# A change to a kernel

A Trainium2 kernel in raw Bass. Each change is traced through the code before it is run; then its result is given, and at the end why.

## The inputs

From the reference program:

~~~python
kernel_name = 'mk_adaln_d1_jaxref_r4_6c6e47'
_drawn_inputs = setup_inputs
def setup_inputs(seed: int=0):
    np.random.seed(seed)
    _w = jnp.asarray
    def _L0_attn_setup():
        import jax, jax.numpy as jnp
        import numpy as np
        D_MODEL = 256
        N_HEADS = 16
        HEAD_DIM = D_MODEL // N_HEADS
        NEG_INF = jnp.float32(-1e+30)
        def _alibi_causal_mask(S, dtype):
            q = jnp.arange(S)[:, None]
            k = jnp.arange(S)[None, :]
            return jnp.where(k <= q, -(q - k).astype(dtype), NEG_INF)
        key = jax.random.key(seed)
        ks = jax.random.split(key, 5)
        B, S, D = (4, 512, D_MODEL)
        scale = 1.0 / np.sqrt(D)
        x = jax.random.normal(ks[0], (B, S, D), dtype=jnp.float32)
        w_qkv = jax.random.normal(ks[1], (3 * D, D), dtype=jnp.float32) * scale
        b_qkv = jnp.zeros((3 * D,), dtype=jnp.float32)
        w_out = jax.random.normal(ks[2], (D, D), dtype=jnp.float32) * scale
        b_out = jnp.zeros((D,), dtype=jnp.float32)
        return {'x': x, 'w_qkv': w_qkv, 'b_qkv': b_qkv, 'w_out': w_out, 'b_out': b_out}
    _L0_attn_in = _L0_attn_setup()
    def _L0_ffn_setup():
        import jax, jax.numpy as jnp
        import numpy as np
        TOP_P = 0.3
        key = jax.random.key(seed)
        k1, k2, k3, k4 = jax.random.split(key, 4)
        B, S, D, H, E = (4, 1024, 256, 256, 8)
        x = jax.random.normal(k1, (B, S, D), dtype=jnp.float32)
        gate_W = jax.random.normal(k2, (E, D), dtype=jnp.float32) / np.float32(np.sqrt(D))
        expert_W = jax.random.normal(k3, (E, H, D), dtype=jnp.float32) / np.float32(np.sqrt(D))
        out_W = jax.random.normal(k4, (D, H), dtype=jnp.float32) / np.float32(np.sqrt(H))
        return {'x': x, 'gate_W': gate_W, 'expert_W': expert_W, 'out_W': out_W}
    _L0_ffn_in = _L0_ffn_setup()
    _L0_c = _w((lambda *s: np.random.randn(*s).astype(np.float32) * 0.05)(32, 256))
    _L0_wmod = _w((lambda *s: np.random.randn(*s).astype(np.float32) * 0.05)(256, 6 * 256) * 256 ** (-0.5))
    _d = {'L0_attn_x': _L0_attn_in['x'], 'L0_attn_w_qkv': _L0_attn_in['w_qkv'], 'L0_attn_b_qkv': _L0_attn_in['b_qkv'], 'L0_attn_w_out': _L0_attn_in['w_out'], 'L0_attn_b_out': _L0_attn_in['b_out'], 'L0_ffn_gate_W': _L0_ffn_in['gate_W'], 'L0_ffn_expert_W': _L0_ffn_in['expert_W'], 'L0_ffn_out_W': _L0_ffn_in['out_W'], 'L0_c': _L0_c, 'L0_wmod': _L0_wmod}
    _x0 = _d['L0_attn_x']
    _d['L0_attn_x'] = jax.random.normal(jax.random.fold_in(jax.random.key(seed), 1), (32, 512, 256), dtype=_x0.dtype)
    del _x0
    return _d
def setup_inputs(seed=0):
    import zlib
    import numpy as np
    out = dict(_drawn_inputs(seed))
    spreads = {'L0_attn_b_qkv': (0.0, 0.294), 'L0_attn_b_out': (0.0, 0.32)}
    factors = {}
    for name, (base, spread) in spreads.items():
        noise = np.random.default_rng([zlib.crc32(name.encode()), seed]).standard_normal(out[name].shape)
        drawn = base * np.exp(spread * noise) if base else spread * noise
        out[name] = jnp.asarray(drawn.astype(out[name].dtype))
    for name, factor in factors.items():
        out[name] = (out[name] * factor).astype(out[name].dtype)
    return out
~~~

## The kernel

This version passes the check below. Parts that the changes do not touch are left out, as marked.

~~~python
from contextlib import ExitStack
import numpy as np
import concourse.bass as bass
from concourse import mybir
F32 = mybir.dt.float32
F16 = mybir.dt.float16
BF16 = mybir.dt.bfloat16
ALU = mybir.AluOpType
ACT = mybir.ActivationFunctionType
AX = mybir.AxisListType
P = 128
WS = 16.0
FS = 4 * WS * WS
QONE = 64.0
EPS = 1e-5
TOP_P = 0.3
SLOTS = 16
PE_AT = {
    0: [(0, "out", 0, -2), (3, "ta", 0, 1)],
    1: [(0, "out", 1, -2), (3, "mt", 1, 0)],
    2: [(0, "ta", 1, 1), (2, "pv", 3, -1)],
    3: [],
# ... lines 23 to 35 left out
BANK = {("ta", 0): 1, ("ta", 1): 0, ("mt", 1): 1, ("qk", 0): 1, ("qk", 1): 0, ("t2", 0): 1, ("t2", 1): 0,
# ... lines 37 to 39 left out
ACT_AT = {
# ... lines 41 to 56 left out
DVE_AT = {
# ... lines 58 to 63 left out
    7: [(3, "bn_a", 0, 2), (3, "bn_a", 1, 2), (3, "rmax", 3, 0)],
    8: [(0, "qk_lo", 2, 1), (0, "zs", 0, -2)],
    10: [(0, "qk_lo", 3, 1), (1, "bn_a", 2, 2), (2, "zs", 1, -2), (2, "bn_a", 3, 2)],
    11: [(0, "ag_a", 0, 2)],
    12: [(3, "zs", 2, -2)],
    13: [(1, "zs", 3, -2), (1, "rmax", 0, 1)],
}
POOL_AT = {
# ... lines 72 to 77 left out
SP_AT = {
# ... lines 79 to 87 left out
C_LOADS, M_LOADS, W_LOADS = 2, 2, 9
SILU, SILU_T, MOD, GAIN, WO_P, OW_T, WEIGHTS, ROWS = 3, 5, 9, 16, 18, 21, 31, 37
PE_SILU_T, PE_MOD, PE_TURNED, PE_MOE = 1, 2, 3, 4
HALF = 64
PARTS = 48
MX_ROWS = 49
ST_ROWS = 50
STACK_DMAS = 4
NEG = -1e30
def build(nc, x, w_qkv, b_qkv, w_out, b_out, gate_w, expert_w, out_w, cond, wmod,
          ident_d, mask_d, kaug_d, qaug_d, out):
    NB, S, D = x.shape
    H, HD = 16, 16
    QT = S // P
    DC = D // P
    E = gate_w.shape[0]
    HP = H // 2
    assert (S, D, QT, DC) == (512, 256, 4, 2) and E == 8
    ctx = ExitStack()
    with ctx:
        def sb(name, shape, dt):
            return ctx.enter_context(nc.sbuf_tensor(name, shape, dt))
        def sem(name):
            return ctx.enter_context(nc.semaphore(name))
        def dram(name, shape, dt):
            return nc.dram_tensor(name, shape, dt, kind="Internal").ap()
        ps = ctx.enter_context(nc.psum_tensor("ps", [P, 8, 512], F32))
        ST, MX, MISC = 0, 3, 6
# ... lines 116 to 126 left out
        bv = sb("bv", [P, DC], F32)
        modT = sb("modT", [P, NB, 8], F32)
        qs = sb("qs", [P, HP, S], F16)
        kz = sb("kz", [P, HP, S], F16)
# ... lines 131 to 169 left out
        hl_c = sb("hl_c", [P, DC, S], F16)
        gmax = sb("gmax", [P, QT], F32)
        gsub = sb("gsub", [P, QT, E], F32)
        gexp = sb("gexp", [P, QT, E], F32)
# ... lines 174 to 180 left out
        z0 = sb("z0", [P, QT, D], F32)
        zs = sb("zs", [P, QT, D], F32)
        zg = sb("zg", [P, QT, D], F32)
        res = sb("res", [P, QT, D], F32)
        neg_half = sb("neg_half", [P, QT], F32)
        spare = prob[:].rearrange("p a b -> p (a b)")
        taken = [0]
        def lend(rows, *dims):
            size = int(np.prod(dims))
            got = spare[0:rows, taken[0]:taken[0] + size]
            taken[0] += size
            if len(dims) == 2:
                got = got.rearrange("p (a b) -> p a b", a=dims[0])
            if len(dims) == 3:
                got = got.rearrange("p (a b c) -> p a b c", a=dims[0], b=dims[1])
            return got
# ... lines 197 to 212 left out
        def sm(name):
            if name not in s:
                s[name] = sem(name)
            return s[name]
# ... lines 217 to 229 left out
        def wait(eng, name, value):
            if value > 0:
                eng.wait_ge(s[name], value)
        READ = {"ta": ("hha_ready", 2), "qk": ("qk_lo", 4), "mt": ("nm_ready", 4), "t2": ("hhc_ready", 2),
                "gate": ("gate_step", 8), "moe": ("zs_ready", 4), "v": ("v_evicted", 2), "out": ("ot_ready", 2),
                "pv": ("ou_ready", 4)}
        def live(b):
            return 0 <= b < NB
        def iterations(eng, one, first=-2):
            for i in range(first, NB + 2):
                one(i)
        early = ("load_a", "bn_a", "ag_a", "norm_a")
        def play(i, t, table, steps, part=None):
            for place in range(4):
                for at, name, n, off in table.get(t, []):
                    if at == place and live(i + off) and not (name in early and i + off == 0):
                        steps[name](i + off, n)
                if part is not None and place < 3:
                    part(i, t, place)
        SIDE = [(t, name, n, off) for t in range(SLOTS) for at, name, n, off in sorted(PE_AT.get(t, []), key=lambda x: x[0])]
        def before(name, n, b):
            at = [k for k, x in enumerate(SIDE) if x[1:3] == (name, n)][0]
            i = b - SIDE[at][3]
            for back in range(1, 3 * len(SIDE)):
                laps, k = divmod(at - back, len(SIDE))
                _, other, m, off = SIDE[k]
                if BANK[other, m] == BANK[name, n] and live(i + off + laps):
                    return other, m, i + off + laps
            return None
        def max_at(i, t):
            return (i + 1, t - 8) if t >= 8 else (i, t + 8)
        CHUNK = [[(0, 0, 1), (1, 1, 1), (2, 2, 1), (3, 3, 1)], [(0, 1, 3), (2, 3, 1)], [(1, 2, 2)]]
        PCOL = {0: 4 * P, 1: 8 * P, 2: 7 * P}
        BLOCKS = [4, 4, 2]
        MX_AT = [(0, 5), (11, 1), (7, 1)]
        MOVES = [6, 2, 2]
        ROWS_AT = [[(0, 0, 1, 0), (1, 1, 1, 1), (2, 2, 1, 2), (3, 3, 1, 3)], [(3, 0, 3, 1), (2, 1, 1, 0)],
                   [(1, 0, 1, 0), (2, 0, 1, 1)]]
        def mask_key(u):
            return mk[:, u * P:(u + 1) * P]
        EYE = mk[:, 4 * P:4 * P + 4 * HALF]
        @block.sync
        def _(sp):
            def ld(name, dst, src, **kw):
                sp.dma_start(dst, src, **kw).then_inc(s[name], 16)
# ... lines 275 to 293 left out
            def load_a(b, _):
                wait(sp, "xna_ready", b * QT)
                sp.dma_start(xa[:], x[b].rearrange("(t p) d -> p t d", p=P)).then_inc(s["xa_loaded"], 16)
            def store_qk(b, n):
                wait(sp, "qk_lo", b * 4 + n + 1)
                for g in (n // 2 * 2, n // 2 * 2 + 1):
                    wait(sp, f"stack_loaded{g}", b * STACK_DMAS * 16)
                both = 1 - n % 2
                sp.dma_start(qk_d[n % 2, n // 2, :, both:both + 2, :], qk_st[:, n % 2]).then_inc(
                    s[f"qk_stored{n}"], 16)
                sp.dma_start(qk_d[n % 2, n // 2, :, 2 * (n % 2), :], qk_st[:, n % 2, 0]).then_inc(s[f"qk_stored{n}"], 16)
            def load_stack(b, g):
                c, at = g // 2, 64 * (g % 2)
                wait(sp, f"qk_stored{2 * c}", (b + 1) * 32)
                wait(sp, f"qk_stored{2 * c + 1}", (b + 1) * 32)
                wait(sp, "st_ready", b * 48 - 48 + 12 * (g + 1))
                done = s[f"stack_loaded{g}"]
                pr = slice(2 * g, 2 * g + 2)
                src = qk_d[:, c, at:at + 64].rearrange("k (a j r) l t -> k a j (r l) t", a=2, j=2)
                for j in range(2):
                    rows = slice(HALF * j, HALF * j + PARTS)
                    sp.dma_start(qs[rows, pr, :], src[0, :, j].rearrange("a r t -> r a t")).then_inc(done, 16)
                    sp.dma_start(kz[rows, pr, :], src[1, :, j].rearrange("a r t -> r a t")).then_inc(done, 16)
            def load_aug(b, g):
                wait(sp, "nm_ready", b * 4 + g + 1)
                sp.dma_start(qs[MX_ROWS::HALF, 2 * g:2 * g + 2, :].rearrange("j a (t q) -> j (a t) q", t=QT),
                             negm[:]).then_inc(s["aug_loaded"], 16)
            def store_ou(b, g):
                wait(sp, "ou_ready", b * 4 + g + 1)
                wait(sp, "oc_loaded", b * 16)
                wait(sp, "zc_loaded", b * 16)
                sp.dma_start(ou_d[P * g:P * (g + 1), :], ou[:, g, :]).then_inc(s["ou_stored"], 16)
            def load_z(b, _):
                wait(sp, "ou_stored", (b + 1) * 64)
                wait(sp, "zr_ready", b)
                sp.dma_start(zc[:], ou_d.rearrange("(h r) (u t) -> h r u t", r=32, u=4)[:, 16]).then_inc(
                    s["zc_loaded"], 16)
            def load_o(b, _):
                wait(sp, "ou_stored", (b + 1) * 64)
                wait(sp, "om_ready", b * 2)
                src = ou_d.rearrange("(h r) t -> r h t", r=32)[0:HD]
                sp.dma_start(oc[:].rearrange("p c t -> p (c t)"), src).then_inc(s["oc_loaded"], 16)
            def store_rz(b, _):
                wait(sp, "zr_ready", b + 1)
                wait(sp, "rz_loaded", b * 16)
                sp.dma_start(rz_d.rearrange("h (u t) -> (h u) t", u=4), zr[:]).then_inc(s["rz_stored"], 16)
            def load_rz(b, _):
                wait(sp, "rz_stored", (b + 1) * 16)
                wait(sp, "om_ready", b * 2)
                src = rz_d.rearrange("(o h) t -> o h t", o=1).broadcast_to([HD, H, S])
                sp.dma_start(rz[:].rearrange("p c t -> p (c t)"), src).then_inc(s["rz_loaded"], 16)
            def load_c(b, _):
                wait(sp, "xg_ready", b)
                sp.dma_start(xc[:], x[b].rearrange("(t p) d -> p t d", p=P)).then_inc(s["xc_loaded"], 16)
            def load_ga(b, _):
                wait(sp, "ot_ready", b * 2)
                wait(sp, "rows_stored", 16)
                src = rows_d[b:b + 1, 0:2 * D].rearrange("o (k d) -> o k d", k=2).broadcast_to([P, 2, D])
                sp.dma_start(ga_bc[:], src).then_inc(s["ga_loaded"], 16)
            def load_gb(b, _):
                wait(sp, "zg_ready", b * 2)
                wait(sp, "rows_stored", 16)
                sp.dma_start(gb_bc[:], rows_d[b:b + 1, 2 * D:3 * D].broadcast_to([P, D])).then_inc(
                    s["gb_loaded"], 16)
            def store_res(b, _):
                wait(sp, "res_ready", (b + 1) * 2)
                sp.dma_start(out[b].rearrange("(t p) d -> p t d", p=P), res[:]).then_inc(s["res_stored"], 16)
            steps = dict(load_stack=load_stack, store_ou=store_ou, load_gb=load_gb, load_aug=load_aug, load_c=load_c,
                         store_qk=store_qk, load_a=load_a, load_z=load_z, load_o=load_o, load_ga=load_ga, store_rz=store_rz,
                         load_rz=load_rz, store_res=store_res)
            def one(i):
                for t in range(SLOTS):
                    if (i, t) == (-2, 1):
                        wait(sp, "set_dve", ROWS)
                        sp.dma_start(rows_d, mrow).then_inc(s["rows_stored"], 16)
                    play(i, t, SP_AT, steps)
# ... lines 370 to 372 left out
        def _(pe):
            mm = nc.tensor.matmul
            def turn(n, src, rows=P):
                return nc.tensor.transpose(ps[:, n // 4, (n % 4) * P:(n % 4) * P + rows], src, ident[0:rows, 0:rows])
            pe.wait_ge(s["ld_c"], C_LOADS * 16)
            pe.wait_ge(s["set_dve"], SILU)
# ... lines 379 to 383 left out
            for n, part in enumerate((1, 0, 4, 3)):
                for c in range(DC):
                    for k in range(DC):
                        col = part * D + c * P
                        mm(ps[:, 6, (2 * n + c) * NB:(2 * n + c + 1) * NB], wm_nat[:, k, col:col + P],
                           c_silu_t[:, k, :], start=(k == 0), stop=(k == DC - 1))
            for n, part in enumerate((2, 5)):
                for k in range(DC):
                    x_ = mm(ps[0:NB, 7, n * D:(n + 1) * D], c_silu_t[:, k, :],
                            wm_nat[:, k, part * D:(part + 1) * D], start=(k == 0), stop=(k == DC - 1))
            x_.then_inc(s["set_pe"], 1)
# ... lines 395 to 410 left out
            def experts():
                pe.wait_ge(s["set_dve"], WEIGHTS)
                for c in range(DC):
                    for e in range(2):
                        for k in range(DC):
                            mm(ps[:, ST + c, e * D:(e + 1) * D], ex_nat[:, e, k, c * P:(c + 1) * P],
                               ow_t[:, k, :], start=(k == 0), stop=(k == DC - 1))
                for c in range(DC):
                    x_ = mm(ps[0:NB, ST + 2, 0:D], bv_rep[:, c, :], wo_f[:, c, :], start=(c == 0), stop=(c == DC - 1))
                x_.then_inc(s["set_pe"], 1)
            def products(dst, pairs):
                for n, (a, b) in enumerate(pairs):
                    x_ = mm(dst, a, b, start=(n == 0), stop=(n == len(pairs) - 1))
                return x_
            def to(name, n, b):
                prev = before(name, n, b)
                if prev is not None:
                    pname, pn, pb = prev
                    rd, per = READ[pname]
                    wait(pe, rd, pb * per + (2 if pname == "gate" else pn + 1))
                return ps[:, MISC + BANK[name, n], :]
            def ta(b, n):
                dst = to("ta", n, b)
                wait(pe, "xna_ready", (b + 1) * QT)
                for t in range(QT):
                    x_ = nc.tensor.transpose(dst[:, t * P:(t + 1) * P], xn_a[:, t, n * P:(n + 1) * P], ident[:])
                x_.then_inc(s["ta_ready"], 1)
            def t2(b, n):
                dst = to("t2", n, b)
                wait(pe, "xnc_ready", (b + 1) * QT)
                for t in range(QT):
                    x_ = nc.tensor.transpose(dst[:, t * P:(t + 1) * P], xn_c[:, t, n * P:(n + 1) * P], ident[:])
                x_.then_inc(s["t2_ready"], 1)
            def qk(b, n):
                dst = to("qk", n, b)
                wait(pe, "hla_ready", (b + 1) * 2)
                col = (n % 2) * D + (n // 2) * P
                w = slice(col, col + P)
                pairs = []
                for c in range(DC):
                    pairs += [(wqkv_hi[:, c, w], hh_a[:, c, :]), (wqkv_hi[:, c, w], hl_a[:, c, :]),
                              (wqkv_lo[:, c, w], hh_a[:, c, :])]
                products(dst, pairs).then_inc(s["qk_ready"], 1)
            def v_(b, n):
                dst = to("v", n, b)
                wait(pe, "hla_ready", (b + 1) * 2)
                for u in range(2):
                    t = slice((2 * n + u) * P, (2 * n + u + 1) * P)
                    pairs = []
                    for c in range(DC):
                        pairs += [(hh_a[:, c, t], wqkv_hi[:, c, 2 * D:]), (hh_a[:, c, t], wqkv_lo[:, c, 2 * D:]),
                                  (hl_a[:, c, t], wqkv_hi[:, c, 2 * D:])]
                    x_ = products(dst[:, u * D:(u + 1) * D], pairs)
                x_.then_inc(s["v_ready"], 1)
            def mt(b, n):
                dst = to("mt", n, b)
                wait(pe, "mxt_ready", b * 4 + n + 1)
                nc.tensor.transpose(dst[0:16, 0:P], mxt[:, n, :], ident[:]).then_inc(s["mt_ready"], 1)
            def out_(b, n):
                dst = to("out", n, b)
                wait(pe, "ol_ready", (b + 1) * 2)
                for u in range(2):
                    t = slice((2 * n + u) * P, (2 * n + u + 1) * P)
                    pairs = []
                    for c in range(DC):
                        pairs += [(oh[:, c, t], wo_hi[:, c, :]), (oh[:, c, t], wo_lo[:, c, :]),
                                  (ol[:, c, t], wo_hi[:, c, :])]
                    x_ = products(dst[:, u * D:(u + 1) * D], pairs)
                x_.then_inc(s["out_ready"], 1)
            def gate(b, _):
                dst = to("gate", 0, b)
                wait(pe, "hlc_ready", (b + 1) * 2)
                for u in range(QT):
                    t = slice(u * P, (u + 1) * P)
                    pairs = []
                    for c in range(DC):
                        pairs += [(hh_c[:, c, t], gw_hi[:, c, :]), (hh_c[:, c, t], gw_lo[:, c, :]),
                                  (hl_c[:, c, t], gw_hi[:, c, :])]
                    x_ = products(dst[:, u * E:(u + 1) * E], pairs)
                x_.then_inc(s["gate_ready"], 1)
            def moe(b, n):
                dst = to("moe", n, b)
                wait(pe, "hlc_ready", (b + 1) * 2)
                t = slice(n * P, (n + 1) * P)
                pairs = []
                for c in range(DC):
                    pairs += [(hh_c[:, c, t], moe_hi[:, c, :]), (hh_c[:, c, t], moe_lo[:, c, :]),
                              (hl_c[:, c, t], moe_hi[:, c, :])]
                products(dst, pairs).then_inc(s["moe_ready"], 1)
            def score(b, h, n, m):
                rows = slice(HALF * (h % 2), HALF * (h % 2) + ST_ROWS)
                half = slice(HALF * (h % 2), HALF * (h % 2) + HALF)
                bank = ps[:, ST + n, :]
                if n == 0 and m < 2:
                    x_ = mm(bank.rearrange("p (t k) -> p t k", t=QT)[:, :, HALF * m:HALF * m + HALF], mask_key(2 + m)[half],
# ... lines 506 to 513 left out
            def row_score(b, pos, h, n, m):
                rows = slice(HALF * (h % 2), HALF * (h % 2) + MX_ROWS)
                half = slice(HALF * (h % 2), HALF * (h % 2) + HALF)
                bank = ps[:, MX + n, :]
                if n == 0 and m < 2:
                    x_ = mm(bank.rearrange("p (t k) -> p t k", t=QT)[:, :, HALF * m:HALF * m + HALF], mask_key(m)[half],
# ... lines 520 to 559 left out
            def one(i):
                if i == 0:
                    pe.wait_ge(s["set_dve"], ROWS)
                for t in range(SLOTS):
                    if (i, t) == (-1, 1):
                        experts()
                    play(i, t, PE_AT, steps, both)
            iterations(pe, one)
        @block.scalar
        def _(act):
# ... lines 570 to 573 left out
            def exp(b, h, n):
                if n == 0 and h % 4 == 0:
                    wait(act, "pv_done", b * 4 + h // 4 - 1)
                wait(act, "st_ready", b * 48 + 3 * h + n + 1)
                at, w = [(0, 512), (512, 512), (1024, 256)][n]
                nc.scalar.activation(prob[:, h % 8, at:at + w], ps[:, ST + n, 0:w], ACT.Exp,
                                     scale=1.0 / FS).then_inc(s["exp_done"], 1)
            def turned(name, ready, mod, hf, hh, hf_sem, hh_sem, hl_sem, users):
                def full(b, n):
                    wait(act, ready, b * 2 + n + 1)
                    wait(act, hl_sem, b * 2)
                    nc.scalar.activation(hf[:, n, :], ps[:, MISC + BANK[name, n], :], ACT.Identity,
                                         bias=modT[:, b, mod + 2 + n:mod + 3 + n],
                                         scale=modT[:, b, mod + n:mod + n + 1]).then_inc(s[hf_sem], 1)
                def high(b, n):
                    wait(act, ready, b * 2 + n + 1)
                    for user, per in users:
                        wait(act, user, b * per)
                    nc.scalar.activation(hh[:, n, :], ps[:, MISC + BANK[name, n], :], ACT.Identity,
                                         bias=modT[:, b, mod + 2 + n:mod + 3 + n],
                                         scale=modT[:, b, mod + n:mod + n + 1]).then_inc(s[hh_sem], 1)
                return full, high
            def qk_hi(b, n):
                wait(act, "qk_ready", b * 4 + n + 1)
                k = n % 2
                if n >= 2:
                    wait(act, f"qk_stored{n - 2}", (b + 1) * 32)
                else:
                    wait(act, f"qk_stored{n + 2}", b * 32)
                nc.scalar.activation(qk_st[:, k, 0, :], ps[:, MISC + BANK["qk", n], :], ACT.Identity,
                                     bias=bqk[:, 2 * k + n // 2:2 * k + n // 2 + 1]).then_inc(s["qk_hi"], 1)
            def vst_(b, n):
                wait(act, "v_ready", b * 2 + n + 1)
                wait(act, "va_ready", b * 4)
                nc.scalar.activation(vst[:, 2 * n:2 * n + 2, :],
                                     ps[:, MISC + BANK["v", n], :].rearrange("p (u d) -> p u d", u=2),
                                     ACT.Copy, scale=1.0 / WS).then_inc(s["v_evicted"], 1)
            def negm_(b, n):
                wait(act, "mt_ready", b * 4 + n + 1)
                wait(act, "aug_loaded", (b * 4 + n) * 16)
                nc.scalar.activation(negm[:], ps[0:16, MISC + BANK["mt", n], 0:P], ACT.Copy,
                                     scale=-1.0 / FS).then_inc(s["nm_ready"], 1)
            def z0_(b, n):
                wait(act, "moe_ready", b * 4 + n + 1)
                wait(act, "scl_ready", b + 1)
                wait(act, "zs_ready", b * 4)
                nc.scalar.activation(z0[:, n, :], ps[:, MISC + BANK["moe", n], 0:D], ACT.Copy,
                                     scale=scl[:, 0, n:n + 1]).then_inc(s["z0_ready"], 1)
            def sums_out(b, g):
                wait(act, "pv_done", b * 4 + g + 1)
                if g == 0:
                    wait(act, "ou_stored", b * 64)
                nc.scalar.activation(ou[:, g, :], ps[:, MISC + BANK["pv", g], :], ACT.Copy).then_inc(s["ou_ready"], 1)
            def gate_exp(b, _):
                wait(act, "gate_step", b * 8 + 2)
                wait(act, "gate_step", b * 8)
                nc.scalar.activation(gexp[:], gsub[:], ACT.Exp, scale=1.0 / WS).then_inc(s["gate_exp"], 1)
            def o_hi(b, c):
                wait(act, "om_ready", b * 2 + c + 1)
                wait(act, "out_ready", b * 2)
                wait(act, "ol_ready", b * 2)
                nc.scalar.activation(oh[:, c, :], om[:, c, :], ACT.Copy).then_inc(s["oh_ready"], 1)
            def one(i):
                if i == 0:
                    act.wait_ge(s["set_dve"], ROWS)
                    act.wait_ge(s["rows_stored"], 16)
                for t in range(SLOTS):
                    if (i, t) == (-1, 1):
                        act.wait_ge(s["set_dve"], WEIGHTS)
                        act.wait_ge(s["ld_w"], W_LOADS * 16)
                    play(i, t, ACT_AT, steps, lambda i, t, n: live(i) and exp(i, t, n))
            hf_a_, hh_a_ = turned("ta", "ta_ready", 0, hf_a, hh_a, "hfa_ready", "hha_ready", "hla_ready",
                                  [("v_ready", 2), ("qk_ready", 4)])
            hf_c_, hh_c_ = turned("t2", "t2_ready", 4, hf_c, hh_c, "hfc_ready", "hhc_ready", "hlc_ready",
                                  [("moe_ready", 4), ("gate_ready", 1)])
            steps = dict(hf_a=hf_a_, hh_a=hh_a_, hf_c=hf_c_, hh_c=hh_c_, qk_hi=qk_hi, vst=vst_, negm=negm_, z0=z0_,
                         ou=sums_out, gate_exp=gate_exp, oh=o_hi)
            iterations(act, one)
        @block.vector
        def _(dve):
            v = nc.vector
            k = [0]
            def step(ins):
                k[0] += 1
                ins.then_inc(s["set_dve"], 1)
                dve.wait_ge(s["set_dve"], k[0])
            def stats(xt, st, loaded, per, name, norm):
                def one_tile(b, t):
                    wait(dve, loaded, (b + 1) * 16 if per == 16 else b * 2 + t // 2 + 1)
                    wait(dve, norm, b * QT)
                    v.bn_stats(st[:, t, :], xt[:, t, :]).then_inc(s[name], 1)
                return one_tile
            def aggregate(st, mv, ve, nm, names, norm, rs):
                s_st, s_ag, s_rdy = names
                def whole(b, _):
                    wait(dve, norm, b * QT)
                    wait(dve, s_st, (b + 1) * QT)
                    for t in range(QT):
                        v.bn_aggr(mv[:, t, :], st[:, t, :]).then_inc(s[s_ag], 1)
                    wait(dve, s_ag, (b + 1) * QT)
                    wait(dve, rs, b)
                    v.tensor_scalar(ve[:], mv[:, :, 1], EPS, None, ALU.add).then_inc(s[s_rdy], 1)
                    v.tensor_scalar(nm[:], mv[:, :, 0], -1.0, None, ALU.mult).then_inc(s[s_rdy], 1)
                return whole
            def qk_lo(b, n):
                wait(dve, "qk_hi", b * 4 + n + 1)
                kk = n % 2
                v.scalar_tensor_tensor(qk_st[:, kk, 1, :], ps[:, MISC + BANK["qk", n], :],
                                       bqk[:, 2 * kk + n // 2:2 * kk + n // 2 + 1], qk_st[:, kk, 0, :], ALU.add,
                                       ALU.subtract).then_inc(s["qk_lo"], 1)
            def ot_(b, n):
                wait(dve, "out_ready", b * 2 + n + 1)
                wait(dve, "ga_loaded", (b + 1) * 16)
                wait(dve, "x1_ready", b * 2)
                v.tensor_tensor(ot[:, 2 * n:2 * n + 2, :], ps[:, MISC + BANK["out", n], :].rearrange("p (u d) -> p u d", u=2),
                                ga_bc[:, 0:1, :].broadcast_to([P, 2, D]), ALU.mult).then_inc(s["ot_ready"], 1)
            def zs_(b, n):
                wait(dve, "z0_ready", b * 4 + n + 1)
                wait(dve, "zg_ready", b * 2)
                v.scalar_tensor_tensor(zs[:, n, :], ps[:, MISC + BANK["moe", n], D:2 * D], scl[:, 1, n:n + 1], z0[:, n, :],
                                       ALU.mult, ALU.add).then_inc(s["zs_ready"], 1)
            def did(b, m):
                wait(dve, "gate_step", b * 8 + m)
            def spread8(a):
                return a[:].rearrange("p (t o) -> p t o", o=1).broadcast_to([P, QT, E])
            def gate_max(b, _):
                lg = ps[:, MISC + BANK["gate", 0], 0:QT * E].rearrange("p (t e) -> p t e", t=QT)
                wait(dve, "gate_ready", b + 1)
                v.tensor_reduce(gmax[:], lg, AX.X, ALU.max).then_inc(s["gate_step"], 1)
                did(b, 1)
                v.tensor_tensor(gsub[:], lg, spread8(gmax), ALU.subtract).then_inc(s["gate_step"], 1)
            def gate_sum(b, _):
                wait(dve, "gate_exp", b + 1)
                v.tensor_reduce(gsum[:], gexp[:], AX.X, ALU.add).then_inc(s["gate_step"], 1)
                did(b, 3)
                v.reciprocal(grec[:], gsum[:]).then_inc(s["gate_step"], 1)
            def gate_p(b, _):
                did(b, 4)
                v.tensor_tensor(gp[:], gexp[:], spread8(grec), ALU.mult).then_inc(s["gate_step"], 1)
                did(b, 5)
                v.tensor_scalar(gtop[:], gp[:], TOP_P, None, ALU.is_gt).then_inc(s["gate_step"], 1)
            def gate_count(b, _):
                did(b, 6)
                v.tensor_reduce(gcnt[:], gtop[:], AX.X, ALU.add).then_inc(s["gate_step"], 1)
                did(b, 7)
                v.tensor_scalar(gcnt0[:], gcnt[:], -1.0 / WS, float(E) / WS, ALU.mult, ALU.add).then_inc(s["gate_step"], 1)
            def gate_scale(b, _):
                wait(dve, "zs_ready", b * 4)
                wait(dve, "z0_ready", b * 4)
                did(b, 8)
                v.tensor_tensor(scl[:, 0, :], gcnt0[:], gp[:, :, 0], ALU.mult)
                v.scalar_tensor_tensor(scl[:, 1, :], gcnt[:], 1.0 / WS, gp[:, :, 1], ALU.mult,
                                       ALU.mult).then_inc(s["scl_ready"], 1)
            def gate_rest(b, _):
                gate_sum(b, 0)
                gate_p(b, 0)
                gate_count(b, 0)
                gate_scale(b, 0)
            def maxima(b, pos, n):
                g, h = pos // 4, pos ^ 1
                at = (h % 2) * 2 + h % 4 // 2
                wait(dve, "mx_ready", b * 48 + 3 * pos + n + 1)
                bank = ps[:, MX + n, 0:BLOCKS[n] * P]
                first, apart = MX_AT[n]
                v.tensor_reduce(mxp[:, g % 2, at, first:first + apart * (BLOCKS[n] - 1) + 1:apart],
                                bank.rearrange("p (m k) -> p m k", k=P), AX.X, ALU.max).then_inc(s["mx_read"], 1)
            def rows_max(b, g):
                wait(dve, "mx_read", b * 48 + 12 * (g + 1))
                wait(dve, "mt_ready", b * 4 + g - 3)
                v.tensor_reduce(mxt[:, g, :], mxp[:, g % 2].rearrange("p h (m k) -> p (h m) k", k=4), AX.X,
                                ALU.max).then_inc(s["mxt_ready"], 1)
            def invert(b, _):
                wait(dve, "zc_loaded", (b + 1) * 16)
                wait(dve, "rz_stored", b * 16)
                v.reciprocal(zr[:], zc[:]).then_inc(s["zr_ready"], 1)
            steps = dict(
                bn_a=stats(xa, st_a, "xa_loaded", 16, "lna_stats", "xna_ready"),
                bn_c=stats(x1, st_c, "x1_ready", 2, "lnc_stats", "xnc_ready"),
                ag_a=aggregate(st_a, mv_a, ve_a, nm_a, ("lna_stats", "lna_aggr", "lna_ready"), "xna_ready", "rsa_ready"),
                ag_c=aggregate(st_c, mv_c, ve_c, nm_c, ("lnc_stats", "lnc_aggr", "lnc_ready"), "xnc_ready", "rsc_ready"),
                qk_lo=qk_lo, ot=ot_, zs=zs_, gate_max=gate_max, gate_rest=gate_rest, gate_sum=gate_sum, gate_p=gate_p,
                gate_count=gate_count, gate_scale=gate_scale, invert=invert, rmax=rows_max)
            dve.wait_ge(s["ld_c"], C_LOADS * 16)
            dve.wait_ge(s["set_act"], 1)
            step(v.tensor_scalar(c_exp, c_exp, 1.0, None, ALU.add))
            step(v.reciprocal(c_exp, c_exp))
            step(v.tensor_tensor(c_silu, c_exp, c_nat, ALU.mult))
            assert k[0] == SILU
            dve.wait_ge(s["set_pe"], PE_SILU_T)
            flat = ps[:].rearrange("p a b -> p (a b)")
            for c in range(DC):
                step(v.tensor_copy(c_silu_t[:, c, :], flat[:, (22 + c) * P:(22 + c) * P + NB]))
            assert k[0] == SILU_T
            for t in range(QT):
                steps["bn_a"](0, t)
            steps["ag_a"](0, 0)
            dve.wait_ge(s["set_pe"], PE_MOD)
            dve.wait_ge(s["ld_m"], M_LOADS * 16)
            for n in range(4):
                src = ps[:, 6, 2 * n * NB:2 * (n + 1) * NB].rearrange("p (c b) -> p c b", c=2)
                step(v.tensor_scalar(modT[:, :, 2 * n:2 * n + 2].rearrange("p b c -> p c b"), src,
                                     1.0 if n % 2 == 0 else 0.0, None, ALU.add))
            assert k[0] == MOD
            g = ps[0:NB, 7, :]
            step(v.tensor_scalar(g_sgn, g, 0.0, 2.0, ALU.is_ge, ALU.mult))
            step(v.tensor_scalar(g_sgn, g_sgn, -1.0, None, ALU.add))
            step(v.tensor_tensor(g_abs, g, g_sgn, ALU.mult))
            step(v.tensor_scalar(g_abs, g_abs, 0.25, None, ALU.max))
            step(v.tensor_tensor(g_abs, g_abs, g_sgn, ALU.mult))
            step(v.tensor_scalar(mrow[:, 0:D], g_abs[:, 0:D], 1.0 / WS, None, ALU.mult))
            step(v.tensor_copy(mrow[:, 2 * D:3 * D], g_abs[:, D:2 * D]))
            assert k[0] == GAIN
            dve.wait_ge(s["ld_w"], W_LOADS * 16)
            for u in range(DC):
                step(v.tensor_copy(wo_p[:, u, :].rearrange("p (c r a) -> p c r a", c=DC, r=HD),
                                   wo_nat[:, u, :].rearrange("p (a c r) -> p c r a", c=DC, r=HD)))
            assert k[0] == WO_P
            def split(hi, lo, src):
                step(v.tensor_scalar(hi, src, WS, None, ALU.mult))
                step(v.scalar_tensor_tensor(lo, src, WS, hi, ALU.mult, ALU.subtract))
            dve.wait_ge(s["set_pe"], PE_TURNED)
            dve.wait_ge(s["ld_w"], W_LOADS * 16)
            step(v.tensor_copy(ow_t.rearrange("p c n -> p (c n)"), flat[:, 16 * P:20 * P]))
            step(v.tensor_copy(wo_f.rearrange("p c n -> p (c n)"), flat[:, 12 * P:16 * P]))
            step(v.tensor_copy(bv_rep, bv[:].rearrange("p (c o) -> p c o", o=1).broadcast_to([P, DC, NB])))
            assert k[0] == OW_T
            split(wqkv_hi[:].rearrange("p c n -> p (c n)"), wqkv_lo[:].rearrange("p c n -> p (c n)"),
                  flat[:, 0:12 * P])
            split(wo_hi[:].rearrange("p c n -> p (c n)"), wo_lo[:].rearrange("p c n -> p (c n)"),
                  flat[:, 12 * P:16 * P])
            for c in range(DC):
                split(gw_hi[:, c, :], gw_lo[:, c, :], flat[:, (20 + c) * P:(20 + c) * P + E])
            step(v.tensor_scalar(bqk[:], b_raw, WS, None, ALU.mult))
            step(v.tensor_copy(mk[:], m_nat))
            assert k[0] == WEIGHTS
            dve.wait_ge(s["set_ready"], 2)
            def split_experts():
                dve.wait_ge(s["set_pe"], PE_MOE)
                for c in range(DC):
                    split(moe_hi[:, c, :], moe_lo[:, c, :], ps[:, ST + c, :])
                step(v.tensor_tensor(bo_bc, ps[0:NB, ST + 2, 0:D], bo_bc, ALU.add))
                step(v.tensor_tensor(mrow[:, D:2 * D], g_abs[:, 0:D], bo_bc, ALU.mult))
                assert k[0] == ROWS
            def one(i):
                for t in range(SLOTS):
                    if (i, t) == (-1, 7):
                        split_experts()
                    bm, pos = max_at(i, t)
                    play(i, t, DVE_AT, steps, lambda i, t, n: live(bm) and maxima(bm, pos, n))
            iterations(dve, one)
        @block.gpsimd
        def _(pool):
            q = nc.gpsimd
            def norm(b, xt, xn, ve, nm, rs, ready, rs_sem, xn_sem, turned_sem):
                wait(pool, ready, (b + 1) * 2)
                q.tensor_tensor(rs[:], ve[:], neg_half[:], ALU.pow).then_inc(s[rs_sem], 1)
                wait(pool, rs_sem, b + 1)
                wait(pool, turned_sem, b * 2)
                for t in range(QT):
                    q.tensor_scalar(xn[:, t, :], xt[:, t, :], nm[:, t:t + 1], rs[:, t:t + 1], ALU.add,
                                    ALU.mult).then_inc(s[xn_sem], 1)
            def lo_part(hf_sem, hh_sem, hl_sem, hf, hh, hl, users):
                def low(b, n):
                    wait(pool, hh_sem, b * 2 + n + 1)
                    for name, per in users:
                        wait(pool, name, b * per)
                    q.tensor_tensor(hl[:, n, :], hf[:, n, :], hh[:, n, :], ALU.subtract).then_inc(s[hl_sem], 1)
                return low
            def spread(b, g):
                wait(pool, "v_evicted", (b + 1) * 2)
                wait(pool, "pv_done", b * 4 - (3 - g))
                q.tensor_scalar(va[:, :, 4 * g:4 * g + 4, 0:HD],
                                vst[:, :, 64 * g:64 * g + 64].rearrange("p t (h d) -> p t h d", h=4),
                                1.0, 0.0, ALU.mult, ALU.add).then_inc(s["va_ready"], 1)
            def normalise(b, c):
                wait(pool, "oc_loaded", (b + 1) * 16)
                wait(pool, "rz_loaded", (b + 1) * 16)
                wait(pool, "oh_ready", b * 2)
                wait(pool, "ol_ready", b * 2)
                q.tensor_tensor(om[:, c, :], oc[:, c, :], rz[:, c, :], ALU.mult).then_inc(s["om_ready"], 1)
            def o_lo(b, c):
                wait(pool, "oh_ready", b * 2 + c + 1)
                wait(pool, "out_ready", b * 2)
                q.tensor_tensor(ol[:, c, :], om[:, c, :], oh[:, c, :], ALU.subtract).then_inc(s["ol_ready"], 1)
            def add_bias(b, _):
                wait(pool, "xc_loaded", (b + 1) * 16)
                wait(pool, "ga_loaded", (b + 1) * 16)
                wait(pool, "x1_ready", b * 2)
                q.tensor_tensor(xg[:], xc[:], ga_bc[:, 1:2, :].broadcast_to([P, QT, D]), ALU.add).then_inc(s["xg_ready"], 1)
            def residual(b, n):
                wait(pool, "ot_ready", b * 2 + n + 1)
                wait(pool, "xg_ready", b + 1)
                wait(pool, "lnc_stats", b * QT)
                wait(pool, "xnc_ready", b * QT)
                wait(pool, "res_ready", b * 2)
                q.tensor_tensor(x1[:, 2 * n:2 * n + 2, :], ot[:, 2 * n:2 * n + 2, :], xg[:, 2 * n:2 * n + 2, :],
                                ALU.add).then_inc(s["x1_ready"], 1)
            def finish(b, n):
                wait(pool, "zs_ready", b * 4 + 2 * n + 2)
                wait(pool, "gb_loaded", (b + 1) * 16)
                wait(pool, "res_ready", b * 2)
                t = slice(2 * n, 2 * n + 2)
                q.tensor_tensor(zg[:, t, :], zs[:, t, :], gb_bc[:].rearrange("p (o d) -> p o d", o=1).broadcast_to([P, 2, D]),
                                ALU.mult).then_inc(s["zg_ready"], 1)
                wait(pool, "zg_ready", b * 2 + n + 1)
                wait(pool, "res_stored", b * 16)
                q.tensor_tensor(res[:, t, :], zg[:, t, :], x1[:, t, :], ALU.add).then_inc(s["res_ready"], 1)
            def one(i):
                for t in range(SLOTS):
                    play(i, t, POOL_AT, steps)
            steps = dict(
                norm_a=lambda b, _: norm(b, xa, xn_a, ve_a, nm_a, rs_a, "lna_ready", "rsa_ready", "xna_ready", "ta_ready"),
                norm_c=lambda b, _: norm(b, x1, xn_c, ve_c, nm_c, rs_c, "lnc_ready", "rsc_ready", "xnc_ready", "t2_ready"),
                hl_a=lo_part("hfa_ready", "hha_ready", "hla_ready", hf_a, hh_a, hl_a, [("v_ready", 2), ("qk_ready", 4)]),
                hl_c=lo_part("hfc_ready", "hhc_ready", "hlc_ready", hf_c, hh_c, hl_c, [("moe_ready", 4), ("gate_ready", 1)]),
                spread=spread, om=normalise, ol=o_lo, xg=add_bias, x1=residual, finish=finish)
            q.memset(neg_half[:], -0.5).then_inc(s["set_ready"], 1)
            pool.wait_ge(s["set_ready"], 1)
            steps["norm_a"](0, 0)
            q.memset(va[:], 1.0)
            q.memset(mxp[:], -3e38).then_inc(s["set_ready"], 1)
            pool.wait_ge(s["set_ready"], 2)
            iterations(pool, one)
_INS = ["L0_attn_x", "L0_attn_w_qkv", "L0_attn_b_qkv", "L0_attn_w_out", "L0_attn_b_out", "L0_ffn_gate_W",
        "L0_ffn_expert_W", "L0_ffn_out_W", "L0_c", "L0_wmod"]
def constants():
    at = np.arange(P)
    row = at % HALF
    keys = [np.where(at[None, :] < row[:, None] + HALF * u, NEG, 0.0) for u in range(2)]
    queries = [np.where(at[None, :] > row[:, None] + HALF * u, NEG, 0.0) for u in range(2)]
    eye = np.tile(np.where(row[:, None] == np.arange(HALF)[None, :], 1.0, 0.0), (1, 4))
    mask = np.concatenate([*keys, *queries, eye], axis=1).astype(np.float32)
    kaug = np.full((2, 8, 512), FS, np.float16)
    kaug[0] = np.arange(512) * (FS / QONE)
    qaug = np.full((1, 8, 512), QONE, np.float16)
    return {"ident": np.eye(P, dtype=np.float32), "mask": mask, "kaug": kaug, "qaug": qaug}
def kernel(**inputs):
    import concourse.bacc as bacc
    from concourse.bass_utils import run_bass_kernel_spmd
    nc = bacc.Bacc("TRN2", target_bir_lowering=False, num_devices=1)
    arrays = {name: np.ascontiguousarray(inputs[name]) for name in _INS}
    arrays.update(constants())
    args = [nc.dram_tensor(f"in_{name}", a.shape, mybir.dt.from_np(a.dtype), kind="ExternalInput").ap()
            for name, a in arrays.items()]
    shape = arrays["L0_attn_x"].shape
    out = nc.dram_tensor("out_0", shape, F32, kind="ExternalOutput").ap()
    build(nc, *args, out)
    r = run_bass_kernel_spmd(nc, [{f"in_{name}": a for name, a in arrays.items()}], core_ids=[0])
    return r.results[0]["out_0"]
~~~

## The check

Each version is built for the chip and then run in the instruction-level simulator with its race detector on. The run must end, and the outputs must be finite and agree with the reference within bounds. A version can fail by a data race, a semaphore race, a deadlock, NaN or inf, wrong values, a read of memory that it has not written, or a refusal by the build. The simulator fills memory that was never written with NaN and refuses most reads of bytes that still belong to an earlier tile.

## Change 1, to the kernel above

~~~diff
--- before.py
+++ after.py
@@ -811,6 +811,7 @@
                 dve.wait_ge(s["set_pe"], PE_MOE)
                 for c in range(DC):
                     split(moe_hi[:, c, :], moe_lo[:, c, :], ps[:, ST + c, :])
+                v.scalar_tensor_tensor(zs[:].rearrange("p a b -> p (a b)")[:,0:512], ps[:,ST,:], 0.0, res[:].rearrange("p a b -> p (a b)")[:,0:512], ALU.add, ALU.max, accum_out=gmax[:,0:1])
                 step(v.tensor_tensor(bo_bc, ps[0:NB, ST + 2, 0:D], bo_bc, ALU.add))
                 step(v.tensor_tensor(mrow[:, D:2 * D], g_abs[:, 0:D], bo_bc, ALU.mult))
                 assert k[0] == ROWS
~~~

### Trace

1. There is one hunk. Inside `split_experts`, after the two `split(moe_hi...)` calls and before `step(v.tensor_tensor(bo_bc, ...))`, it adds one vector-engine `scalar_tensor_tensor`.
   - Reads: `ps[:, ST, :]` (bank 0, 512 fp32) and the first 512 of the 1024 elements of `res`.
   - Writes: the first 512 elements of `zs`, and `gmax[:,0:1]` through `accum_out`.
   - It carries no `then_inc` and sits outside `step`. No semaphore, shape or allocation changes.

2. Operand shapes. `zs` and `res` are `sb(..., [P, QT, D], F32)`, 4*256 = 1024 per partition, and the slice 0:512 is tiles 0 and 1. `ps[:, 0, :]` is `[128, 512]`, so all three operands agree. `gmax[:,0:1]` is `[128, 1]` fp32. One tensor input lies in PSUM and the other in SBUF; the Trainium skill's PSUM page limits a vector instruction to one PSUM tensor input, so this is within the rule. All operands start at partition 0, and the output goes to SBUF. Space does not grow. Whether the builder takes `accum_out` together with `ALU.max` is not settled by a printed line, so no refusal is concluded.

3. Is bank 0 written and finished? `experts()` runs on the tensor engine at `(i, t) == (-1, 1)`. For c = 0 it writes `ps[:, ST, 0:256]` with e = 0 and `ps[:, ST, 256:512]` with e = 1, on all 128 partitions. The increment is on the last matmul of the `ST + 2` loop, and matmuls complete in program order. `dve.wait_ge(s["set_pe"], PE_MOE)` waits for 4. Every element of this input is therefore present.

4. Can the tensor engine overwrite bank 0 during the new read? Before its i = 0 work it does `pe.wait_ge(s["set_dve"], ROWS)`, 37. The added instruction has no increment, but the counts 36 and 37 come from the two following `step` calls on the same vector queue. The queue is strict FIFO, and a following operation starts after the earlier one has drained, unless it is not held. The following reader uses `ps[0:NB, ST + 2, 0:D]`. The assertion `k[0] == ROWS` stays true, since the new call does not pass through `step`. Scores at i = 0 come behind 37.

5. Who else touches `zs` and `gmax`? `zs_` is the printed writer of `zs`, behind `z0_ready`, and `finish` reads it only after `zs_ready`. For b = 0 both come after the i = 0 work. `gmax` is rewritten in full by `gate_max` before `gsub` reads it, with `did(b, 1)` between. Both values left by the new instruction are dead, so they would not reach the output. Setup views in left-out lines might share `zs`; that cannot be told and is not assumed.

6. Who writes `res` before this read? The printed writer is `finish` on the Pool engine: `q.tensor_tensor(res[:, t, :], zg[:, t, :], x1[:, t, :], ALU.add)`. For b = 0, n = 0 it first does `wait(pool, "zs_ready", b * 4 + 2 * n + 2)`, that is, `zs_ready` >= 2. `zs_ready` rises only in `zs_`, which waits for `z0_ready`. That needs `moe_ready`, hence `hlc_ready`, hence the attention result and `x1` of batch 0. The attention scores of batch 0 need i = 0 on the tensor engine, which waits for `set_dve` 37.

7. The new instruction stands in front of the step that makes 37. On every schedule, then, `finish(0, 0)` runs after it. The printed setup memsets are `neg_half`, `va` and `mxp`, not `res`. `res` is its own `sb` tensor, and the lent scratch is carved from `prob`. No DMA fills `res`; `store_res` only reads it. At i = -1 the operand `res[..., 0:512]` is memory never written, on all 128 partitions.

8. Does a zero or a mask close this? No: the scalar 0.0 applies to the PSUM operand through `ALU.add`, and `ALU.max` then takes `res` directly as its second operand. The NaN fill enters the maximum and the accumulator. The later overwriting of `zs` and `gmax` protects the output, not the read itself. Middle and last batches do not repeat the instruction, as `split_experts` runs once.

9. Weighing: synchronisation, bank 0 and the counts hold on the printed lines. The certain fault, on every schedule, is the read of `res` ahead of its first writer. The forecast is a stop at that read of unwritten memory; the same event might instead show as NaN on the way. A builder objection to `accum_out` is a lesser possibility, and a pass would need the simulator to tolerate the dead NaN.

Verdict before the run: it reads memory that it has not written, or goes out of bounds (chance of passing: 15 in 100).

### Result

The version read memory that it had not written, or went out of bounds.

~~~text
RuntimeError: Attempt to read data for sbuf tensor res (id: 74) accessed memory that's uninitialized
~~~

## Trying a fix

Steps 6 to 8 found this fault: the message's tensor `res` (id 74) is the `res[...][:,0:512]` operand, read at i = -1 before `finish` first writes it. A repair can fill those 512 elements beforehand; `v.memset` through `step` does so on the same queue, raising `ROWS` from 37 to 38.

~~~diff
--- before.py
+++ after.py
@@ -87,5 +87,5 @@
 }
 C_LOADS, M_LOADS, W_LOADS = 2, 2, 9
-SILU, SILU_T, MOD, GAIN, WO_P, OW_T, WEIGHTS, ROWS = 3, 5, 9, 16, 18, 21, 31, 37
+SILU, SILU_T, MOD, GAIN, WO_P, OW_T, WEIGHTS, ROWS = 3, 5, 9, 16, 18, 21, 31, 38
 PE_SILU_T, PE_MOD, PE_TURNED, PE_MOE = 1, 2, 3, 4
 HALF = 64
@@ -812,4 +812,5 @@
                 for c in range(DC):
                     split(moe_hi[:, c, :], moe_lo[:, c, :], ps[:, ST + c, :])
+                step(v.memset(res[:, 0:2, :], 0.0))
                 v.scalar_tensor_tensor(zs[:].rearrange("p a b -> p (a b)")[:,0:512], ps[:,ST,:], 0.0, res[:].rearrange("p a b -> p (a b)")[:,0:512], ALU.add, ALU.max, accum_out=gmax[:,0:1])
                 step(v.tensor_tensor(bo_bc, ps[0:NB, ST + 2, 0:D], bo_bc, ALU.add))
~~~

The memset covers tiles 0 and 1, exactly the 512 elements read, and `step` waits for its completion. The count becomes 31 + 4 + 1 + 2 = 38, matching `ROWS`, and the printed waiters use that name. `finish` overwrites `res` only after work behind 38. Remaining risks are a left-out literal 37, a left-out view sharing `res` or `zs`, and the accumulator write to `gmax`; all seem small. Chance of passing: 87 in 100.

The patched version passed the check.

The pass confirms that the first 512 elements of `res` are now written in time and that 38 suits the printed and left-out waiters; the patched version was not run on a chip. It removes the undefined read and keeps the added instruction whole. By the printed code the instruction's results are dead, so the memset changes nothing in the output and the patch only quiets the check. It adds one more waited vector step in setup, and the second operand becomes a constant zero. Filling `res` was one repair and not the only one: an input already written at that point would also satisfy the rule. The pass does not test the dead results in `zs` and `gmax`.

## Why change 1 failed

The rule comes from the check: an operand of a vector instruction has to be written before it is read, even where the result is discarded. Before the change, order protected `res`: among the printed lines only `store_res` reads it, behind `res_ready`, which `finish` raises.

On a chip (not run) the results in `zs` and `gmax` are dead: `zs_` rewrites each 256-wide row and `gate_max` rewrites all of `gmax` before use. By the code, only the checker objects.

The trace in hindsight. Steps 6 and 7 decided it, and they hold. Step 6 goes the long way, through attention scores whose placing in `both` is left out. The printed `DVE_AT` gives the order directly: `zs` 0 and 1 stand at slots 8 and 10 with offset -2, so batch 0 gets them at i = 2, on the same queue as the new read at i = -1. Step 4 leans on a drain it then qualifies, "unless it is not held", so its closing is loose, though nothing in the finding needs it. The first result settles the doubt in steps 2 and 9: the build accepted `accum_out` with `ALU.max`, since the run reached a read. It also settles step 7: nothing in the left-out lines had written all the bytes of `res` read there. The run stopped at the read itself, so the NaN of step 8 entered neither the maximum nor the accumulator. The patched version passed with the instruction unchanged, so neither its accumulator output nor its missing increment is a second fault to this check.

To carry over. When an added instruction takes an existing buffer as an input, find the first writer of the bytes that it reads and that writer's place in the schedule; results that are later overwritten do not excuse the read to this check.
